# A change to a kernel

A Trainium2 kernel in Tile. Each change is traced through the code before it is run; then its result is given, and at the end why.

## The inputs

From the reference program:

~~~python
kernel_name = 'mk_metaformer_d1_conv_nchw384_9ec653'
~~~

The reference program's inputs, by name, type and shape:

~~~text
x: float32 [8, 384, 32, 32]
L0_conv_ln_w: float32 [384]
L0_conv_ln_b: float32 [384]
L0_conv_in_proj_w: float32 [1536, 384]
L0_conv_conv_w: float32 [768, 3]
L0_conv_conv_b: float32 [768]
L0_conv_x_proj_w: float32 [56, 768]
L0_conv_dt_proj_w: float32 [768, 24]
L0_conv_dt_proj_b: float32 [768]
L0_conv_A_log: float32 [768, 16]
L0_conv_D: float32 [768]
L0_conv_out_proj_w: float32 [384, 768]
L0_conv_mlp_w1: float32 [1536, 384]
L0_conv_mlp_b1: float32 [1536]
L0_conv_mlp_w2: float32 [384, 1536]
L0_conv_mlp_b2: float32 [384]
L0_ffn_W1: float32 [1536, 384]
L0_ffn_b1: float32 [1536]
L0_ffn_W2: float32 [384, 1536]
L0_ffn_b2: float32 [384]
~~~

## The kernel

This version passes the check below. Parts that the changes do not touch are left out, as marked.

~~~python
import heapq
from collections import Counter
from contextlib import ExitStack, contextmanager
import numpy as np
import concourse.bass as bass
import concourse.tile as tile
from concourse import mybir
from concourse._compat import with_exitstack
from concourse.masks import make_identity
F32 = mybir.dt.float32
AF = mybir.ActivationFunctionType
ALU = mybir.AluOpType
AX = mybir.AxisListType
PSUM = bass.MemoryType.PSUM
DRAM = bass.MemoryType.DRAM
P = 128
B, C, L = 8, 384, 1024
KC = C // P
DI = 768
KD = DI // P
NS = 16
R = 24
# ... lines 23 to 28 stand in the diff
DQ = P // SQ
NQUAD = NS // SQ
NJ = DI // DQ
DP = 2 * DQ
NP = DI // DP
G = P // DQ
TG = T // G
POOL_TILES = True
NUM_GROUPS = 5
GS_B = B // NUM_GROUPS
NQ = NUM_GROUPS * GS_B
# ... lines 40 to 45 left out
MM = 0.86
# ... lines 47 to 59 left out
def c_act(n):
    return 0.25 + n * 0.00084
def c_dve(n):
    return 0.19 + n * 0.00102
# ... lines 64 to 67 left out
class Clock:
    WINDOW, LOW, HIGH = 3.413, 0.4, 0.82
    def __init__(self):
        self.window, self.busy, self.slow = 0, 0.0, True
    def run(self, now, cost):
        while cost > 0:
# ... lines 74 to 77 left out
            step = min(cost, MM / 2)
# ... lines 79 to 82 left out
class Ring:
    def __init__(self, make, bufs):
        self.make = make
        self.free = [0.0] * bufs
        self.made, self.taken = Counter(), Counter()
class Piece:
    def __init__(self, ring, lane, shape, name):
        self.ring, self.lane, self.shape, self.name = ring, lane, shape, name
        self.index, self.real = ring.made[lane], None
# ... lines 92 to 99 stand in the diff
        self.real, self.parts = real, {}
    def __getitem__(self, part):
        return self, part
class Op:
    __slots__ = (
        "engine", "cost", "emit", "prio", "slack", "table", "size",
        "wants", "next", "ready", "tiles", "others", "settle",
    )
class Plan:
    ENGINES = ("PE", "ACT", "DVE", "POOL", "SP")
    def __init__(self):
        self.ops = []
        self.prio = (0,)
# ... lines 113 to 117 left out
    def add(self, engine, cost, emit, r=(), w=(), claim=(), table=None, size=0, others=None):
        op = Op()
        op.engine, op.cost, op.emit, op.table = engine, cost, emit, table
        op.others, op.settle = others or {}, None
        op.size, op.prio = size, (*self.prio, len(self.ops))
        op.next, op.ready, op.tiles = [], 0.0, []
        op.slack = SLACK if self.prio[0] < 0 else 0.0
        deps = set()
        def parts_of(t):
            t, part = t if isinstance(t, tuple) else (t, None)
            if t not in op.tiles:
                op.tiles.append(t)
                if t.ring is not None:
                    t.left += 1
            if part is None:
                if None not in t.parts:
                    t.parts[None] = [None, []]
                return list(t.parts.values())
            if part not in t.parts:
                whole = t.parts.get(None)
                t.parts[part] = [whole[0], list(whole[1])] if whole else [None, []]
            return [t.parts[part]]
        for t in claim:
            t.left += 1
            op.tiles.append(t)
        for t in r:
            for p in parts_of(t):
                if p[0] is not None:
                    deps.add(p[0])
                p[1].append(op)
        for t in w:
            for p in parts_of(t):
                if p[0] is not None:
                    deps.add(p[0])
                deps.update(p[1])
                p[0], p[1] = op, []
        deps.discard(op)
        op.wants = len(deps)
        for d in deps:
            d.next.append(op)
        self.ops.append(op)
        return op
    def run(self):
# ... lines 161 to 165 left out
        table, dma_free, clock = None, 0.0, Clock()
# ... lines 167 to 208 left out
        while left:
# ... lines 210 to 253 left out
            if op.table is not None and op.table != table:
                cost += LOAD_TABLE
                table = op.table
# ... lines 257 to 266 left out
            for n in op.next:
# ... lines 268 to 270 left out
                ) + (DRAIN if e == "PE" != n.engine else 0.0))
# ... lines 272 to 275 left out
class Layer:
    def __init__(self, ctx, tc, a, out):
        self.tc, self.nc, self.a, self.out = tc, tc.nc, a, out
        self.plan = Plan()
        def pool(name, **kw):
            return ctx.enter_context(tc.tile_pool(name=name, bufs=1, **kw))
        self.const = pool("const")
        sbuf, psum, dram = pool("sbuf"), pool("psum", space=PSUM), pool("dram", space=DRAM)
        def ring(tag, bufs, where=sbuf):
            def make(shape, name):
# ... lines 286 to 299 stand in the diff
        }
        def handed(name, shape):
            return Fixed(dram.tile(shape, F32, name=name))
        self.dram = {}
        for b in range(B):
            self.dram["dt", b] = handed(f"dt_d{b}", [DI, L])
            self.dram["dtx", b] = handed(f"dtx_d{b}", [KC, P, 2 * L])
            for name in ("xc", "z", "yg"):
                self.dram[name, b] = handed(f"{name}_d{b}", [KD, 2, P, T])
            self.dram["rows", b] = handed(f"rows_d{b}", [2 * NS, L])
            if b < NQ:
                self.dram["mid", b] = handed(f"mid_d{b}", [C, L])
                self.dram["y1", b] = handed(f"y1_d{b}", [P, KH, L])
        self.bin = {
            "W1": handed("bin_w1", [KH, P, KC, P]), "W2": handed("bin_w2", [KC, P, KH, P]),
        }
        self.constants()
        first = psum.tile([P, T], F32, tag="y", name="first", bufs=1)
        self.nc.tensor.matmul(
            first, self.ones, self.one.to_broadcast([P, T]), start=True, stop=True
        )
        self.plan.spare = self.piece("mm", [P, T], "spare")
        self.plan.fill = lambda: self.nc.tensor.matmul(
            self.plan.spare.real[:, : 2 * P], self.ones,
            self.one.to_broadcast([P, 2 * P]), start=True, stop=True,
# ... lines 325 to 330 stand in the diff
        one, self.eps_m, self.eps_f = (small[:, i : i + 1] for i in range(3))
        for at, value in ((one, 1.0), (self.eps_m, E1 * E2), (self.eps_f, E_FFN)):
            nc.vector.memset(at, value)
        self.one, self.ones = one, one.to_broadcast([P, P])
        self.ident = ident = const.tile([P, P], F32, name="ident")
        make_identity(nc, ident)
        self.fold = const.tile([P, DQ], F32, name="fold")
        nc.vector.tensor_reduce(
            self.fold, ident.rearrange("p (d n) -> p d n", n=SQ), AX.X, ALU.add
        )
        self.join = const.tile([P, DP + 2 * NS], F32, name="join")
        nc.vector.memset(self.join, 0.0)
        for at, of, k in ((0, 0, R), (DQ, 0, R), (DP, DQ, 2 * NS)):
# ... lines 344 to 350 stand in the diff
            return v
        names = ("ln_w", "ln_b", "mlp_b2", "b2", "conv_b", "dt_proj_b", "D", "D_pair", "mlp_b1", "b1")
        sizes = [KC] * 4 + [KD] * 3 + [NP] + [KH] * 2
        vecs, at = vec("vecs", sum(sizes)), 0
        parts = {}
        for name, k in zip(names, sizes):
            parts[name], at = vecs[:, at : at + k], at + k
        self.ln_w, self.ln_b, self.mlp_b2, self.b2 = (parts[n] for n in names[:4])
        self.conv_b, self.dt_b, self.d_unit, self.d_pair = (parts[n] for n in names[4:8])
        self.mlp_b1, self.b1 = parts["mlp_b1"], parts["b1"]
        self.conv_w = const.tile([P, KD, 3], F32, name="conv_w")
        nc.scalar.dma_start(self.conv_w, a["conv_w"])
        self.a_neg = const.tile([P, NJ * NQUAD], F32, name="a_neg")
# ... lines 364 to 366 left out
    def load(self, to, view, src, r=(), size=0, cost=0.4):
        self.plan.add(
            "SP", cost, lambda: self.nc.sync.dma_start(view(to.real), src), r=r, w=[to],
            size=size,
        )
    def store(self, dst, frm, view, w, size, cost=0.4):
        t = frm[0] if isinstance(frm, tuple) else frm
        self.plan.add(
            "SP", cost, lambda: self.nc.sync.dma_start(dst, view(t.real)), r=[frm], w=w,
            size=size,
        )
    def rows_moved(self, t, parts, move, r, w):
        n = P // len(parts)
        for i, mem in enumerate(parts):
            self.plan.add(
                "SP", 0.35, lambda i=i, mem=mem: move(t.real[i * n : (i + 1) * n, :], mem),
                r=r, w=w(i), size=4 * n * T,
            )
    def weights(self, ring, k, src, r=()):
        w = self.piece(ring, [P, k, P], ring)
        self.load(w, lambda t: t, src, r=r, size=4 * P * k * P, cost=0.34)
        return w
    def matmuls(self, p, w, t, k0, n, start, stop, r, claim, w0=0):
# ... lines 390 to 396 stand in the diff
    def mm3(self, w, t, r, claim, name):
        p = self.piece("mm", [P, T], name)
        self.matmuls(p, w, t, 0, KC, True, True, r, claim)
        return p
    def act(self, out, in_, func, cost, r, w, table=None, **kw):
        self.plan.add(
            "ACT", cost,
            lambda: self.nc.scalar.activation(out(), in_(), func, **{
                k: v() if callable(v) else v for k, v in kw.items()
            }),
            r=r, w=w, table=table,
        )
    def affine(self, out, in_, r, w, bias=0.0, scale=1.0, n=T, pool=False):
        nc = self.nc
        plain = isinstance(bias, float) and isinstance(scale, float)
# ... lines 412 to 429 left out
    def norm(self, t, eps, scale):
        nc, add = self.nc, self.plan.add
# ... lines 432 to 443 left out
        def spread(src, name):
            p = self.piece("mm", [P, T], name)
            def emit():
                for g in range(G):
                    one = self.ident[:, g * DQ : g * DQ + 1].to_broadcast([P, P])
# ... lines 449 to 454 left out
        mean = self.piece("rstd", [P, TG], "mean")
        self.affine(lambda: mean.real, lambda: p_sum.real, [p_sum], [mean], scale=-1.0 / C, n=TG)
        p_mean = spread(mean, "p_mean")
        add("DVE", c_dve(KC * T), lambda: nc.vector.tensor_add(
            t.real, t.real, p_mean.real.unsqueeze(1).to_broadcast([P, KC, T])
        ), r=[p_mean], w=[t])
# ... lines 461 to 464 left out
        self.act(
            lambda: rstd.real, lambda: p_var.real, AF.Sqrt, c_act(TG), r=[p_var], w=[rstd],
            table="sqrt", bias=eps, scale=scale,
        )
        add("DVE", 0.93, lambda: nc.vector.reciprocal(rstd.real, rstd.real), w=[rstd])
        p_r = spread(rstd, "p_r")
        add("DVE", c_dve(KC * T), lambda: nc.vector.tensor_mul(
            t.real, t.real, p_r.real.unsqueeze(1).to_broadcast([P, KC, T])
        ), r=[p_r], w=[t])
    def s1(self, b):
        nc, a, add = self.nc, self.a, self.plan.add
        halo = self.piece("halo", [P, KD, 2], "halo")
        r_t, r_w, r_z, r_x = ("t_n", "w_b", "yg", "hid") if b == 1 else (
# ... lines 478 to 489 stand in the diff
            with self.plan.lane(14 if b == 1 else 4):
                self.load(t, lambda x: x, src, size=4 * P * KC * T)
                self.norm(t, self.eps_m, (1.0 + E2) / C)
                for k in range(KC):
                    self.affine(
                        lambda k=k: t.real[:, k, :], lambda k=k: t.real[:, k, :], [], [t[k]],
                        self.ln_b[:, k : k + 1], self.ln_w[:, k : k + 1], pool=True,
# ... lines 497 to 522 stand in the diff
                    self.affine(
                        lambda m=m: halo.real[:, m, :], lambda pm=pm: pm.real[:, T - 2 :], [pm],
                        [halo[m]], n=2,
                    )
# ... lines 527 to 550 stand in the diff
            def low(w=w, xc=xc, p_dbc=p_dbc):
                for k in range(KC):
# ... lines 553 to 559 stand in the diff
            self.affine(lambda dbc=dbc: dbc.real, lambda p_dbc=p_dbc: p_dbc.real, [p_dbc], [dbc])
            p_all = self.piece("mm", [P, T], "p_all")
            n_all = DP + 2 * NS
            add("PE", MM, lambda dbc=dbc, p_all=p_all: nc.tensor.matmul(
                p_all.real[:n_all, :], self.join, dbc.real, start=True, stop=True
            ), r=[dbc], w=[p_all])
            self.affine(
                lambda dbc=dbc: dbc.real[:n_all, :], lambda p_all=p_all: p_all.real[:n_all, :],
                [p_all], [dbc],
# ... lines 569 to 575 stand in the diff
                else:
                    w, before = self.weights(r_w, KC, a["dt_proj_w"][1]), w
                ws = [w, w] if k % KC != 2 else [before, w]
                pds = [self.piece("mm", [P, T], "p_dt") for _ in range(2)]
                def two(k=k, pds=pds, dbc=dbc, ws=ws):
                    for i in range(2):
                        rows = slice(i * DQ, (i + 1) * DQ)
                        nc.tensor.matmul(
# ... lines 584 to 617 stand in the diff
            self.scan(b, None, None)
    def scan(self, b, half, state):
        nc, add = self.nc, self.plan.add
        rows = self.dram["rows", b]
        both = range(2)
        halves = both if half is None else (half,)
        cols = slice(0, L) if half is None else HALVES[half]
        n = cols.stop - cols.start
        wide = L // n
        def load(to, view, src, r, size):
            self.plan.add("SP", 0.53, lambda: nc.sync.dma_start(view(), src), r=r, w=[to],
                          size=size)
        def quad_rows(i):
            r = self.piece(f"bc{i}", [P, n], f"bc{i}")
            src = rows.real[i * SQ : (i + 1) * SQ, cols].unsqueeze(0).to_broadcast([DQ, SQ, n])
            load(r, lambda: r.real, src, [rows[h] for h in halves], 4 * P * n)
            return r
        per_p = G // wide
        b_q, c_q = {}, {}
        for m in range(KC * per_p):
            p, r0 = m // per_p, m % per_p * wide
            py = self.piece("y", [P, T], "py")
            tiles = [[(2 * p + i, r0)] for i in both] if half is None else [
                [(2 * p + i, r0 + x) for i in both] for x in both]
            def rows_of(d, p=p, r0=r0):
                if half is None:
# ... lines 644 to 654 stand in the diff
            self.act(lambda py=py: py.real, lambda xr=xr: xr.real, AF.Identity, c_act(T),
                     r=[xr], w=[py], scale=skip[:, m : m + 1])
            dtxs = self.piece("dtx_r", [P, wide, n, 2], "dtx_r")
            d = self.dram["dtx", b]
            at = 2 * cols.start
            for x in range(wide):
                src = d.real[p, r0 + x :: G, at : at + 2 * n].unsqueeze(1)
                load(dtxs[x], lambda x=x, t=dtxs: t.real[:, x].rearrange("p n i -> p (n i)"),
                     src.to_broadcast([DQ, SQ, 2 * n]), [d[p, h] for h in halves], 8 * P * n)
            dts = []
            d = self.dram["dt", b]
            for groups in tiles:
                r = self.piece("dt_r", [P, wide, n], "dt_r")
# ... lines 668 to 680 stand in the diff
                )
                batch.append((q, u))
                if len(batch) < BATCH:
                    continue
                def sums(py=py, batch=batch):
                    for q, u in batch:
                        parts = [u.real[:, 0, h, i] for i in both for h in HALVES] if (
                            half is None) else [u.real[:, x, :, i] for i in both for x in both]
                        for g, hc in enumerate(parts):
                            nc.tensor.matmul(
                                py.real[g * DQ : (g + 1) * DQ, :], self.fold, hc,
                                start=False, stop=(q == NQUAD - 1), skip_group_check=True,
                            )
                with self.plan.lane(-1):
                    add("PE", SWITCH + BATCH * MM, sums, r=[u for _, u in batch], w=[py])
                batch = []
            zr = unit("z")
# ... lines 698 to 704 stand in the diff
                zr.real, py.real, zr.real
            ), r=[py], w=[zr])
            d = self.dram["yg", b]
            self.rows_moved(zr, rows_of(d), lambda at, mem: nc.sync.dma_start(mem, at),
                            r=[zr], w=lambda i, m=m: [d[h, m, i] for h in halves])
    def on_pool(self, q, m):
        return q % 2 == 0 or (q == 1 and m % 4 == 0)
    def scan_pair(self, u, cols, n, dts, dtxs, bq, cq, state, half, on_pool):
        nc, add = self.nc, self.plan.add
        wide = len(cols[0])
        parts = [[u[0], u[1]]] if wide == 1 else [[u[0]], [u[1]]]
        def product(t, x, row):
            nc.gpsimd.tensor_mul(
                u.real[:, x], t.real[:, x], row.real.unsqueeze(2).to_broadcast([P, n, 2])
            )
        for x in range(wide):
            add("POOL", c_pair(2 * n), lambda x=x: product(dtxs, x, bq), r=[dtxs[x], bq],
                w=parts[x])
        for t, mine in enumerate(cols):
            da = self.piece("da", [P, wide, n], "da")
            dt_r = dts[t]
            for i, col in enumerate(mine):
                self.act(
# ... lines 728 to 730 left out
                    scale=self.a_neg[:, col : col + 1],
# ... lines 732 to 734 left out
            to = (lambda i: in_u(i)) if on_pool else (
# ... lines 736 to 749 left out
                    add("POOL", 0.2, lambda t=t, kept=kept: nc.gpsimd.tensor_copy(
                        kept(), u.real[:, t, n - 1, :]), r=[u[t]], w=keep)
# ... lines 752 to 765 left out
        if on_pool:
            for x in range(wide):
                add("POOL", c_pair(2 * n), lambda x=x: product(u, x, cq), r=[cq], w=parts[x])
    def s3(self, b):
        nc, a, add = self.nc, self.a, self.plan.add
        yg_d = self.dram["yg", b]
        for half, cols in enumerate(HALVES):
            t2 = self.piece("t_b", [P, KC, T], "t2")
            if b == B - 1:
                yg = self.last_yg[half]
                late = []
                for m in range(KC):
                    w = self.weights("w6_n" if m == KC - 1 else "w6", KD, a["out_proj_last"][m],
                                     r=[yg[KC]])
                    pm = self.piece("mm", [P, T], "p_out")
                    self.matmuls(pm, w, yg, 0, KD - 1, True, False,
# ... lines 782 to 792 stand in the diff
                    self.matmuls(pm, w, yg, KD - 1, 1, False, True, [yg[KD - 1]], [t2], KD - 1)
# ... lines 794 to 822 stand in the diff
                    )
                ), r=[po], w=[res])
                if b < NQ:
                    mid = self.dram["mid", b]
# ... lines 827 to 838 stand in the diff
        gs = n_out // NUM_GROUPS
        used = NUM_GROUPS * gs
        w_d = self.bin[name]
        src = self.a[name].rearrange("(k p) m -> p k m", p=P)
        by_columns = n_out > T
        pieces = [
            (slice(0, kt), slice(i, i + T)) if by_columns else
            (slice(i // T, i // T + KC * T // n_out), slice(0, n_out))
            for i in (range(0, n_out, T) if by_columns else range(0, kt * T, KC * T * T // n_out))
        ]
        def loaded(ks, ms):
# ... lines 850 to 856 stand in the diff
                pm = self.piece("mm", [P, ms.stop - ms.start], "p_sums")
            def total(ks=ks, w=w, pm=pm):
                for k in range(ks.start, ks.stop):
                    nc.tensor.matmul(
                        pm.real, self.ones, w.real[:, k - ks.start, :],
                        start=(k == 0), stop=(k == kt - 1),
# ... lines 863 to 878 stand in the diff
            def sign(w=w, m0=m0, n=n):
                for g in range(NUM_GROUPS):
                    lo, hi = max(g * gs - m0, 0), min((g + 1) * gs - m0, n)
                    if lo < hi:
                        wg = w.real[:, :, lo:hi]
                        nc.scalar.activation(wg, wg, AF.Sign, bias=mean.real[:, g : g + 1])
            add("ACT", c_act(KC * T) + 0.6, sign, r=[mean], w=[w])
            if m0 + n == used < n_out:
                add("POOL", 0.12, lambda w=w, n=n: nc.gpsimd.memset(w.real[:, :, n:], 0.0), w=[w])
            for m in range(ms.start // P, ms.stop // P):
                self.store(
                    w_d.real[m, :, ks, :], w,
                    lambda t, m=m, m0=m0: t[:, :, m * P - m0 : (m + 1) * P - m0],
                    [w_d[ks.start, m]], 4 * P * (ks.stop - ks.start) * P,
                )
    def quant_scale(self, mx, n):
        nc, add = self.nc, self.plan.add
# ... lines 896 to 898 left out
        add("DVE", 0.17, lambda: nc.vector.tensor_reduce(m1.real, mx.real, AX.X, ALU.max),
            r=[mx[k] for k in range(n)], w=[m1])
        self.act(lambda: diag.real, lambda: self.ident, AF.Identity, c_act(P), r=[m1], w=[diag],
                 scale=lambda: m1.real)
        add("PE", 0.25, lambda: nc.tensor.matmul(
            p_max.real, self.ones, diag.real, start=True, stop=True
        ), r=[diag], w=[p_max])
        def scale():
# ... lines 907 to 915 left out
    def clip(self, view, n, parts, q):
        self.plan.add("POOL", 0.13 + n * 0.0009, lambda: self.nc.gpsimd.tensor_scalar(
            view(), view(), q.real[:, 2:3], q.real[:, 1:2], ALU.min, ALU.max
        ), r=[q], w=parts)
    def ffn(self, b):
        nc, add = self.nc, self.plan.add
        y1_d, mid = self.dram["y1", b], self.dram["mid", b]
        mx = self.piece("small", [P, KH * 2], "mx1")
        tn = []
        for half, cols in enumerate(HALVES):
            t = self.piece("t_n", [P, KC, T], "tn")
            src = mid.real[:, cols].rearrange("(k p) l -> p k l", p=P)
            with self.plan.lane(6):
                self.load(t, lambda x: x, src, r=[mid[half, m] for m in range(KC)],
                          size=4 * P * KC * T)
                self.norm(t, self.eps_f, 1.0 / C)
            tn.append(t)
        w_d = self.bin["W1"]
        need = list(w_d.parts)
        for m in range(KH):
            w = self.weights("w_b", KC, w_d.real[m], r=[w_d[p] for p in need if p[1] == m])
            for h, cols in enumerate(HALVES):
                y = self.piece("res", [P, T], "y1")
                pm = self.mm3(w, tn[h], [tn[h]], [y], "p_y1")
                self.affine(
                    lambda y=y: y.real, lambda pm=pm: pm.real, [pm], [y], self.b1[:, m : m + 1]
                )
                k = 2 * m + h
                add("DVE", 0.67, lambda y=y, k=k: nc.vector.tensor_reduce(
                    mx.real[:, k : k + 1], y.real, AX.X, ALU.max, apply_absolute_value=True
                ), r=[y], w=[mx[k]])
                self.store(y1_d.real[:, m, cols], y, lambda t: t, [y1_d[h, m]], 4 * P * T)
        q1 = self.quant_scale(mx, KH * 2)
        mx2 = self.piece("small", [P, KC * 2], "mx2")
        w_d = self.bin["W2"]
# ... lines 951 to 973 stand in the diff
                    lambda m=m, yh=yh: yh.real[:, m, :], lambda pm=pm: pm.real, [pm], [yh[m]],
                    self.b2[:, m : m + 1],
                )
                k = 2 * m + h
                add("DVE", 0.67, lambda m=m, yh=yh, k=k: nc.vector.tensor_reduce(
                    mx2.real[:, k : k + 1], yh.real[:, m, :], AX.X, ALU.max,
                    apply_absolute_value=True,
                ), r=[yh[m]], w=[mx2[k]])
        q2 = self.quant_scale(mx2, KC * 2)
        for h, cols in enumerate(HALVES):
            yh = y2[h]
            parts = [yh[m] for m in range(KC)]
            self.act(lambda yh=yh: yh.real, lambda yh=yh: yh.real, AF.Identity, c_act(KC * T),
                     r=[q2], w=parts, scale=lambda: q2.real[:, 0:1])
            add("POOL", 0.13 + KC * T * 0.0009, lambda yh=yh: nc.gpsimd.tensor_scalar(
                yh.real, yh.real, Q_HI, Q_LO, ALU.min, ALU.max
            ), w=parts)
            for m in range(KC):
                rows = slice(m * P, (m + 1) * P)
                x1 = self.piece("res", [P, T], "x1")
                self.load(x1, lambda x: x, mid.real[rows, cols], r=[mid[h, m], q2],
                          size=4 * P * T)
                add("POOL", c_pool(T), lambda m=m, yh=yh, x1=x1: nc.gpsimd.tensor_add(
                    x1.real, x1.real, yh.real[:, m, :]
                ), r=[yh[m]], w=[x1])
                self.store(self.out[b][rows, cols], x1, lambda x: x, [], 4 * P * T)
    def write_down(self):
        plan = self.plan
# ... lines 1002 to 1036 left out
    rows = np.zeros((DP, DI), xw.dtype)
# ... lines 1038 to 1078 left out
~~~

## The check

Each version is built for the chip and then run in the instruction-level simulator with its race detector on. The run must end, and the outputs must be finite and agree with the reference within bounds. A version can fail by a data race, a semaphore race, a deadlock, NaN or inf, wrong values, a read of memory that it has not written, or a refusal by the build. The simulator fills memory that was never written with NaN and refuses most reads of bytes that still belong to an earlier tile. Tile gives a tile its slot at its first write; tiles of one tag take their slots in the order in which the code first writes them, while other ready work may be reordered; a deadlock over slots is found when the kernel is built.

## Change 1, to the kernel above

~~~diff
--- before.py
+++ after.py
@@ -23,6 +23,7 @@
 HID = 1536
 KH = HID // P
 HK = KH // 2
+PER = 2
 T = 512
 HALVES = [slice(0, T), slice(T, L)]
 SQ = 4
@@ -92,8 +93,17 @@
         ring.made[lane] += 1
         self.left, self.last = 0, 0.0
         self.parts = {}
+    def at(self, k):
+        return self.real[:, k, :]
     def __getitem__(self, part):
         return self, part
+class Split:
+    def __init__(self, make, n, per):
+        self.pieces, self.per = [make() for _ in range(n // per)], per
+    def at(self, k):
+        return self.pieces[k // self.per].real[:, k % self.per, :]
+    def __getitem__(self, k):
+        return self.pieces[k // self.per][k % self.per]
 class Fixed:
     ring = None
     def __init__(self, real):
@@ -286,14 +296,14 @@
                 return where.tile(shape, F32, tag=tag, name=name, bufs=bufs)
             return Ring(make, bufs)
         self.rings = {
-            "front": ring("front", 2), "t_f": ring("t_f", 2), "w_f": ring("w_f", 3),
+            "front": ring("front", 7), "t_f": ring("t_f", 2), "w_f": ring("w_f", 3),
             "dbc": ring("dbc", 1), "halo": ring("halo", 2),
-            "dt_r": ring("dt_r", 3), "dtx_r": ring("dtx_r", 2), "u": ring("u", 4),
+            "dt_r": ring("dt_r", 3), "dtx_r": ring("dtx_r", 2), "u": ring("u", 3),
             "xr": ring("xr", 1), "zr": ring("zr", 1), "state": ring("state", 1),
             **{f"bc{i}": ring(f"bc{i}", 1) for i in range(2 * NQUAD)},
             "da": ring("da", 2, psum), "y": ring("y", 1, psum),
-            "yg": ring("yg", 1), "hid": ring("hid", 2), "t_b": ring("t_b", 1), "w_b": ring("w_b", 3),
-            "w6": ring("w6", 2), "w6_n": ring("w6_n", 2), "res": ring("res", 2),
+            "yg": ring("yg", 3), "hid": ring("hid", 6), "t_b": ring("t_b", 1), "w_b": ring("w_b", 3),
+            "w6": ring("w6", 2), "w6_n": ring("w6_n", 2), "res": ring("res", 4),
             "t_n": ring("t_n", 2), "small": ring("small", 5),
             "mm": ring("mm", 3, psum), "sq": ring("sq", 1),
             "rstd": ring("rstd", 2),
@@ -325,6 +335,8 @@
         )
     def piece(self, ring, shape, name):
         return Piece(self.rings[ring], self.plan.prio[0], shape, name)
+    def split(self, ring, n, name):
+        return Split(lambda: self.piece(ring, [P, PER, T], name), n, PER)
     def constants(self):
         nc, a, const = self.nc, self.a, self.const
         small = const.tile([P, 3], F32, name="small")
@@ -344,7 +356,7 @@
             nc.vector.tensor_add(
                 self.join[:, at : at + k], ident[:, of : of + k], ident[:, DP + of : DP + of + k]
             )
-        self.edge = const.tile([P, KD, 2], F32, name="edge")
+        self.edge, self.edged = const.tile([P, KD, 3], F32, name="edge"), Fixed(None)
         def vec(name, k):
             v = const.tile([P, k], F32, name=f"v_{name}")
             nc.scalar.dma_start(v, a[name])
@@ -390,7 +402,7 @@
         def emit():
             for k in range(n):
                 self.nc.tensor.matmul(
-                    p.real, w.real[:, w0 + k, :], t.real[:, k0 + k, :],
+                    p.real, w.real[:, w0 + k, :], t.at(k0 + k),
                     start=start and k == 0, stop=stop and k == n - 1,
                 )
         self.plan.add("PE", n * MM, emit, r=[w, *r], w=[p], claim=claim)
@@ -478,12 +490,18 @@
             "t_f", "w_f", "front", "front")
         def by_pair(name, half, t):
             d = self.dram[name, b]
-            self.store(d.real[:, half].rearrange("k p l -> p k l"), t, lambda x: x, [d[half]],
-                       4 * P * KD * T)
-        def tiled(name, half, t):
-            d = self.dram[name, b]
-            to = d.real[:, HALVES[half]].rearrange("(k p) l -> p k l", p=P)
-            self.store(to, t, lambda x: x, [d[half]], 4 * P * KD * T)
+            for p, piece in enumerate(t.pieces):
+                to = d.real[p * PER : (p + 1) * PER, half].rearrange("k p l -> p k l")
+                self.plan.add(
+                    "SP", 0.4, lambda to=to, piece=piece: self.nc.sync.dma_start(to, piece.real),
+                    r=[piece[k] for k in range(PER)], w=[d[half, p]], size=4 * P * PER * T,
+                )
+        def in_place(t, func, table):
+            parts = [t[k] for k in range(KD)]
+            for p, piece in enumerate(t.pieces):
+                mine = parts[p * PER : (p + 1) * PER]
+                self.act(lambda piece=piece: piece.real, lambda piece=piece: piece.real, func,
+                         c_act(PER * T), r=parts if p == 0 else mine, w=mine, table=table)
         def normed(half):
             t = self.piece(r_t, [P, KC, T], "t")
             src = a["x"][b][:, HALVES[half]].rearrange("(k p) l -> p k l", p=P)
@@ -497,26 +515,24 @@
                     )
             return t
         def gate(half, t):
-            z = self.piece(r_z, [P, KD, T], "z")
+            z = self.split(r_z, KD, "z")
             for m in range(KD):
                 w = self.weights(r_w, KC, a["in_proj_w"][KD + m])
-                pm = self.mm3(w, t, [t[k] for k in range(KC)], [z], "p_z")
+                pm = self.mm3(w, t, [t[k] for k in range(KC)], [z.pieces[m // PER]], "p_z")
                 self.affine(
-                    lambda m=m, z=z: z.real[:, m, :], lambda pm=pm: pm.real, [pm], [z[m]]
-                )
-            all_z = [z[m] for m in range(KD)]
-            self.act(lambda z=z: z.real, lambda z=z: z.real, AF.Silu, c_act(KD * T),
-                     r=[], w=all_z, table="silu")
-            by_pair("z", half, z[0])
+                    lambda m=m, z=z: z.at(m), lambda pm=pm: pm.real, [pm], [z[m]]
+                )
+            in_place(z, AF.Silu, "silu")
+            by_pair("z", half, z)
         for half, cols in enumerate(HALVES):
             t = normed(half)
-            xc = self.piece(r_x, [P, KD, T], "xc")
+            xc = self.split(r_x, KD, "xc")
             for m in range(KD):
                 w = self.weights(r_w, KC, a["in_proj_w"][m])
-                pm = self.mm3(w, t, [t[k] for k in range(KC)], [xc], "p_in")
+                pm = self.mm3(w, t, [t[k] for k in range(KC)], [xc.pieces[m // PER]], "p_in")
                 tap = [self.conv_w[:, m, j : j + 1] for j in range(3)]
                 self.affine(
-                    lambda m=m, xc=xc: xc.real[:, m, :], lambda pm=pm: pm.real, [pm], [xc[m]],
+                    lambda m=m, xc=xc: xc.at(m), lambda pm=pm: pm.real, [pm], [xc[m]],
                     self.conv_b[:, m : m + 1], tap[2],
                 )
                 if half == 0:
@@ -527,24 +543,26 @@
                 for s in (1, 2):
                     add("DVE", c_dve(T) + 0.06, lambda m=m, xc=xc, pm=pm, s=s, tap=tap: (
                         nc.vector.scalar_tensor_tensor(
-                            xc.real[:, m, s:], pm.real[:, : T - s], tap[2 - s],
-                            xc.real[:, m, s:], ALU.mult, ALU.add,
+                            xc.at(m)[:, s:], pm.real[:, : T - s], tap[2 - s],
+                            xc.at(m)[:, s:], ALU.mult, ALU.add,
                         )
                     ), r=[pm], w=[xc[m]])
             if half:
-                def edge(xc=xc):
-                    tmp = self.edge
-                    for s in (1, 2):
-                        tp = tmp[:, :, :s]
-                        w = self.conv_w[:, :, 2 - s : 3 - s].to_broadcast([P, KD, s])
-                        nc.gpsimd.tensor_mul(tp, halo.real[:, :, 2 - s :], w)
-                        nc.gpsimd.tensor_add(xc.real[:, :, :s], xc.real[:, :, :s], tp)
-                add("POOL", 1.5, edge, r=[halo[m] for m in range(KD)],
-                    w=[xc[m] for m in range(KD)])
+                def edge():
+                    e, one = self.edge[:, :, :2], self.edge[:, :, 2:]
+                    w = self.conv_w
+                    nc.gpsimd.tensor_mul(e, halo.real, w[:, :, :1].to_broadcast([P, KD, 2]))
+                    nc.gpsimd.tensor_mul(one, halo.real[:, :, 1:], w[:, :, 1:2])
+                    nc.gpsimd.tensor_add(e[:, :, :1], e[:, :, :1], one)
+                add("POOL", 0.9, edge, r=[halo[m] for m in range(KD)], w=[self.edged])
+                for p, piece in enumerate(xc.pieces):
+                    add("POOL", 0.25, lambda p=p, piece=piece: nc.gpsimd.tensor_add(
+                        piece.real[:, :, :2], piece.real[:, :, :2],
+                        self.edge[:, p * PER : (p + 1) * PER, :2],
+                    ), r=[self.edged], w=[piece[k] for k in range(PER)])
             all_m = [xc[m] for m in range(KD)]
-            self.act(lambda xc=xc: xc.real, lambda xc=xc: xc.real, AF.Silu, c_act(KD * T),
-                     r=[], w=all_m, table="silu")
-            by_pair("xc", half, xc[0])
+            in_place(xc, AF.Silu, "silu")
+            by_pair("xc", half, xc)
             p_dbc = self.piece("mm", [P, T], "p_dbc")
             dbc = self.piece("dbc", [P, T], "dbc")
             w = self.weights(r_w, KC, a["x_proj_w"])
@@ -553,7 +571,7 @@
                     for i in range(2):
                         nc.tensor.matmul(
                             p_dbc.real[i * DP : (i + 1) * DP, :],
-                            w.real[:, k, i * DP : (i + 1) * DP], xc.real[:, i * KC + k, :],
+                            w.real[:, k, i * DP : (i + 1) * DP], xc.at(i * KC + k),
                             start=(k == 0), stop=(k == KC - 1),
                         )
             add("PE", 0.26 + KC * MM, low, r=[w, *all_m], w=[p_dbc], claim=[dbc])
@@ -569,7 +587,7 @@
             )
             d = self.dram["rows", b]
             self.store(d.real[:, cols], dbc, lambda x: x[DP:n_all, :], [d[half]], 4 * 2 * NS * T)
-            dt = self.piece(r_x, [P, KD, T], "dt")
+            dt = self.split(r_x, KD, "dt")
             for k in range(0, KD, 2):
                 if k % KC != 2:
                     w = self.weights(r_w, KC, a["dt_proj_w"][k // KC])
@@ -584,34 +602,35 @@
                             pds[i].real, ws[i].real[rows, (k + i) % KC, :], dbc.real[rows, :],
                             start=True, stop=True,
                         )
-                add("PE", MM + 0.2, two, r=[dbc, *dict.fromkeys(ws)], w=pds, claim=[dt])
+                add("PE", MM + 0.2, two, r=[dbc, *dict.fromkeys(ws)], w=pds, claim=[dt.pieces[k // PER]])
                 for i in range(2):
                     self.affine(
-                        lambda k=k + i, dt=dt: dt.real[:, k, :], lambda pd=pds[i]: pd.real,
+                        lambda k=k + i, dt=dt: dt.at(k), lambda pd=pds[i]: pd.real,
                         [pds[i]], [dt[k + i]], self.dt_b[:, k + i : k + i + 1],
                     )
-            self.act(lambda dt=dt: dt.real, lambda dt=dt: dt.real, AF.Softplus, c_act(KD * T),
-                     r=[], w=[dt[k] for k in range(KD)], table="softplus")
+            in_place(dt, AF.Softplus, "softplus")
             d = self.dram["dtx", b]
             for p in range(KC):
                 dtx = self.piece("sq", [P, T, 2], "dtx")
-                two = slice(2 * p, 2 * p + 2)
-                add("POOL", 2.35, lambda two=two, dtx=dtx, xc=xc, dt=dt: nc.gpsimd.tensor_mul(
-                    dtx.real.rearrange("p n i -> p i n"), xc.real[:, two, :], dt.real[:, two, :]
+                add("POOL", 2.35, lambda p=p, dtx=dtx, xc=xc, dt=dt: nc.gpsimd.tensor_mul(
+                    dtx.real.rearrange("p n i -> p i n"), xc.pieces[p].real, dt.pieces[p].real
                 ), r=[xc[2 * p], xc[2 * p + 1], dt[2 * p], dt[2 * p + 1]], w=[dtx])
                 self.store(d.real[p, :, half * L : (half + 1) * L], dtx,
                            lambda x: x.rearrange("p n i -> p (n i)"), [d[p, half]], 4 * P * L)
-            all_dt = [dt[k] for k in range(KD)]
             d = self.dram["dt", b]
-            self.plan.add("SP", 0.4, lambda d=d, dt=dt, cols=cols: nc.sync.dma_start(
-                d.real[:, cols].rearrange("(k p) l -> p k l", p=P), dt.real
-            ), r=all_dt, w=[d[half]], size=4 * P * KD * T)
+            for p, piece in enumerate(dt.pieces):
+                to = d.real[p * PER * P : (p + 1) * PER * P, cols]
+                self.plan.add(
+                    "SP", 0.4, lambda to=to, piece=piece: nc.sync.dma_start(
+                        to.rearrange("(k p) l -> p k l", p=P), piece.real
+                    ), r=[piece[k] for k in range(PER)], w=[d[half, p]], size=4 * P * PER * T,
+                )
             gate(half, t)
     def s2(self, b):
         if b in (0, B - 1):
             state = self.piece("state", [P, NJ * NQUAD], "state")
             if b == B - 1:
-                self.last_yg = [self.piece("front", [P, KD, T], "yg") for _ in range(2)]
+                self.last_yg = [self.split("front", KD, "yg") for _ in range(2)]
             for half in range(2):
                 self.scan(b, half, state)
         else:
@@ -644,11 +663,11 @@
                     all_rows, at = d.real.rearrange("k h p l -> (k h p) l"), 4 * p * P + r0
                     return [all_rows[at : at + G * P - G + 1 : G, :]]
                 return [d.real[2 * p + i, half, r0 + x :: G, :] for i in both for x in both]
-            def unit(name):
+            def unit(name, p=p):
                 r = self.piece(f"{name[0]}r", [P, T], f"{name[0]}r")
                 d = self.dram[name, b]
                 self.rows_moved(r, rows_of(d), lambda at, mem: nc.sync.dma_start(at, mem),
-                                r=[d[h] for h in halves], w=lambda i: [r[i]])
+                                r=[d[h, p] for h in halves], w=lambda i: [r[i]])
                 return r
             skip = self.d_pair if half is None else self.d_unit
             xr = unit("xc")
@@ -668,13 +687,13 @@
                 for i, (k, g) in enumerate(groups):
                     src = d.real[k * P + g : (k + 1) * P : G, cols].unsqueeze(1)
                     load(r[i], lambda i=i, r=r: r.real[:, i, :],
-                         src.to_broadcast([DQ, SQ, n]), [d[h] for h in halves], 4 * P * n)
+                         src.to_broadcast([DQ, SQ, n]), [d[h, p] for h in halves], 4 * P * n)
                 dts.append(r)
             batch = []
             for q in range(NQUAD):
                 if q not in b_q:
                     b_q[q], c_q[q] = quad_rows(q), quad_rows(NQUAD + q)
-                u = self.piece("u", [P, wide, n, 2], "u")
+                u = dtxs if q == NQUAD - 1 else self.piece("u", [P, wide, n, 2], "u")
                 self.scan_pair(
                     u, [[(k * G + g) * NQUAD + q for k, g in groups] for groups in tiles],
                     n, dts, dtxs, b_q[q], c_q[q], state, half, self.on_pool(q, m),
@@ -698,7 +717,7 @@
             if b == B - 1:
                 yg = self.last_yg[half]
                 add("DVE", c_dve(T), lambda m=m, py=py, zr=zr, yg=yg: nc.vector.tensor_mul(
-                    yg.real[:, m, :], py.real, zr.real
+                    yg.at(m), py.real, zr.real
                 ), r=[py, zr], w=[yg[m]])
                 continue
             add("DVE", c_dve(T), lambda py=py, zr=zr: nc.vector.tensor_mul(
@@ -782,11 +801,16 @@
                                  [yg[k] for k in range(KD - 1)], [t2])
                     late.append((w, pm))
             else:
-                yg = self.piece("yg", [P, KD, T], "yg")
-                parts = [yg_d[half, m, i] for m in range(NP) for i in range(G)
-                         if (half, m, i) in yg_d.parts]
-                self.load(yg, lambda t: t, yg_d.real[:, half].rearrange("k p l -> p k l"),
-                          r=parts, size=4 * P * KD * T)
+                yg = self.split("yg", KD, "yg")
+                for p, piece in enumerate(yg.pieces):
+                    src = yg_d.real[p * PER : (p + 1) * PER, half].rearrange("k p l -> p k l")
+                    self.plan.add(
+                        "SP", 0.4, lambda piece=piece, src=src: nc.sync.dma_start(piece.real, src),
+                        r=[yg_d[part] for part in yg_d.parts if part is not None
+                           and part[0] == half and part[1] // (NP // KC) == p],
+                        w=[piece[k] for k in range(PER)], claim=yg.pieces[p:],
+                        size=4 * P * PER * T,
+                    )
             for m in range(KC):
                 if b == B - 1:
                     w, pm = late[m]
@@ -794,29 +818,25 @@
                 else:
                     w = self.weights("w6", KD, a["out_proj_w"][m])
                     pm = self.piece("mm", [P, T], "p_out")
-                    self.matmuls(pm, w, yg, 0, KD, True, True, [yg], [t2])
+                    self.matmuls(pm, w, yg, 0, KD, True, True, [yg[k] for k in range(KD)], [t2])
                 self.affine(
                     lambda m=m, t2=t2: t2.real[:, m, :], lambda pm=pm: pm.real, [pm], [t2[m]]
                 )
-            gs = [self.piece("hid", [P, HK, T], "g") for _ in range(2)]
+            g = self.split("hid", KH, "g")
             for h in range(KH):
-                g, k = gs[h // HK], h % HK
                 w = self.weights("w_b", KC, a["mlp_w1"][h])
-                pm = self.mm3(w, t2, [t2[m] for m in range(KC)], gs[h // HK :], "p_h")
+                pm = self.mm3(w, t2, [t2[m] for m in range(KC)], g.pieces[h // PER :], "p_h")
                 self.affine(
-                    lambda k=k, g=g: g.real[:, k, :], lambda pm=pm: pm.real, [pm], [g[k]],
+                    lambda h=h, g=g: g.at(h), lambda pm=pm: pm.real, [pm], [g[h]],
                     self.mlp_b1[:, h : h + 1],
                 )
-                if k == HK - 1:
-                    self.act(
-                        lambda g=g: g.real, lambda g=g: g.real, AF.Gelu, c_act(HK * T),
-                        r=[], w=[g[k] for k in range(HK)], table="gelu",
-                    )
+                if h % HK == HK - 1:
+                    self.gelu(g, h + 1 - HK)
             for m in range(KC):
                 rows = slice(m * P, (m + 1) * P)
                 res = self.piece("res", [P, T], "res")
-                self.load(res, lambda t: t, a["x"][b, rows, cols], r=[gs[1][0]], size=4 * P * T)
-                po = self.mlp_out(lambda i, m=m: a["mlp_w2"][m, i], "w6", gs, [res], "p_o")
+                self.load(res, lambda t: t, a["x"][b, rows, cols], r=[g[HK]], size=4 * P * T)
+                po = self.mlp_out(lambda i, m=m: a["mlp_w2"][m, i], "w6", g, [res], "p_o")
                 add("DVE", c_dve(T), lambda m=m, res=res, po=po: (
                     nc.vector.scalar_tensor_tensor(
                         res.real, po.real, self.mlp_b2[:, m : m + 1], res.real, ALU.add, ALU.add
@@ -827,12 +847,21 @@
                     self.store(mid.real[rows, cols], res, lambda t: t, [mid[half, m]], 4 * P * T)
                 else:
                     self.store(self.out[b, rows, cols], res, lambda t: t, [], 4 * P * T)
-    def mlp_out(self, src, ring, gs, claim, name, r=()):
+    def gelu(self, g, k0, r=(), **kw):
+        parts = [g[k] for k in range(k0, k0 + HK)]
+        for i in range(0, HK, PER):
+            piece = g.pieces[(k0 + i) // PER]
+            mine = parts[i : i + PER]
+            self.act(lambda piece=piece: piece.real, lambda piece=piece: piece.real, AF.Gelu,
+                     c_act(PER * T), r=[*r, *(parts if i == 0 else mine)], w=mine, table="gelu", **kw)
+    def mlp_out(self, src, ring, g, claim, name, r=()):
         po = self.piece("mm", [P, T], name)
-        for i, g in enumerate(gs):
+        for i in range(2):
             w = self.weights(ring, HK, src(i), r=r)
-            need = [g[k] for k in range(HK)]
-            self.matmuls(po, w, g, 0, HK, i == 0, i == 1, need, claim)
+            for k in range(0, HK, PER):
+                need = [g[i * HK + k + j] for j in range(PER)]
+                self.matmuls(po, w, g, i * HK + k, PER, i + k == 0, i * HK + k + PER == KH, need,
+                             claim, k)
         return po
     def binarise(self, name, kt, n_out):
         nc, add = self.nc, self.plan.add
@@ -850,7 +879,8 @@
             w = self.piece("t_b", [P, ks.stop - ks.start, ms.stop - ms.start], "w")
             self.load(w, lambda t: t, src[:, ks, ms], size=4 * P * KC * T)
             return w
-        sums = self.piece("yg", [P, n_out], "sums")
+        sums = self.piece("small", [P, NUM_GROUPS, 2], "sums")
+        add("DVE", 0.1, lambda: nc.vector.memset(sums.real, 0.0), w=[sums])
         for ks, ms in pieces:
             w = loaded(ks, ms)
             if ks.start == 0:
@@ -863,16 +893,20 @@
                     )
             add("PE", (ks.stop - ks.start) * MM, total, r=[w], w=[pm])
             if ks.stop == kt:
-                add("ACT", 0.59, lambda ms=ms, pm=pm: nc.scalar.copy(sums.real[:, ms], pm.real),
-                    r=[pm], w=[sums])
+                def by_group(ms=ms, pm=pm):
+                    for g in range(NUM_GROUPS):
+                        lo, hi = max(g * gs, ms.start), min((g + 1) * gs, ms.stop)
+                        if lo < hi:
+                            nc.vector.tensor_reduce(
+                                sums.real[:, g, int(lo > g * gs)].unsqueeze(1),
+                                pm.real[:, lo - ms.start : hi - ms.start], AX.X, ALU.add,
+                            )
+                add("DVE", 0.4 + c_dve(ms.stop - ms.start), by_group, r=[pm], w=[sums])
         mean = self.piece("small", [P, NUM_GROUPS], "mean")
         def means():
-            nc.vector.tensor_reduce(
-                mean.real, sums.real[:, :used].rearrange("p (g m) -> p g m", g=NUM_GROUPS),
-                AX.X, ALU.add,
-            )
+            nc.vector.tensor_reduce(mean.real, sums.real, AX.X, ALU.add)
             nc.vector.tensor_scalar_mul(mean.real, mean.real, -1.0 / (gs * kt * P))
-        add("DVE", c_dve(used) + 0.16, means, r=[sums], w=[mean])
+        add("DVE", 0.4, means, r=[sums], w=[mean])
         for ks, ms in pieces:
             w = loaded(ks, ms)
             m0, n = ms.start, min(ms.stop, used) - ms.start
@@ -951,23 +985,21 @@
         need = list(w_d.parts)
         y2 = []
         for h, cols in enumerate(HALVES):
-            gs = [self.piece("hid", [P, HK, T], "gf") for _ in range(2)]
-            for i, g in enumerate(gs):
-                parts = [g[k] for k in range(HK)]
-                add("SP", 0.45, lambda g=g, i=i, cols=cols: nc.sync.dma_start(
-                    g.real, y1_d.real[:, i * HK : (i + 1) * HK, cols]
-                ), r=[y1_d[k, m] for k in range(2) for m in range(KH)], w=parts,
-                    claim=gs[i:], size=4 * P * HK * T)
-                self.clip(lambda g=g: g.real, HK * T, parts, q1)
-                self.act(
-                    lambda g=g: g.real, lambda g=g: g.real, AF.Gelu, c_act(HK * T),
-                    r=[q1], w=parts, table="gelu", scale=lambda: q1.real[:, 0:1],
-                )
+            g = self.split("hid", KH, "gf")
+            for p, piece in enumerate(g.pieces):
+                parts = [piece[k] for k in range(PER)]
+                src = y1_d.real[:, p * PER : (p + 1) * PER, cols]
+                add("SP", 0.45, lambda piece=piece, src=src: nc.sync.dma_start(piece.real, src),
+                    r=[y1_d[h, p * PER + m] for m in range(PER)], w=parts,
+                    claim=g.pieces[p:], size=4 * P * PER * T)
+                self.clip(lambda piece=piece: piece.real, PER * T, parts, q1)
+            for k in (0, HK):
+                self.gelu(g, k, r=[q1], scale=lambda: q1.real[:, 0:1])
             yh = self.piece("t_n", [P, KC, T], "y2")
             y2.append(yh)
             for m in range(KC):
                 pm = self.mlp_out(
-                    lambda i, m=m: w_d.real[m][:, i * HK : (i + 1) * HK, :], "w6_n", gs, [yh], "p_y2",
+                    lambda i, m=m: w_d.real[m][:, i * HK : (i + 1) * HK, :], "w6_n", g, [yh], "p_y2",
                     r=[w_d[p] for p in need if p[1] == m],
                 )
                 self.affine(
~~~

### Trace

1. The hunks in order.
- `PER = 2`. `Piece.at` and class `Split` cut a [P, 6, 512] tile into three 4 KiB pieces.
- Rings: front 2→7, u 4→3, yg 1→3, hid 2→6, res 2→4.
- `edge` gains a third column, and `edged` is added.
- `matmuls` reads `t.at`.
- s1: `by_pair` stores under keys `[half, p]`, with `in_place` activations, split xc/z/dt, a new halo fix, and the dt store under `[half, p]`.
- scan: `unit` and the dt loads read `d[h, p]`. The last quad uses `u = dtxs`.
- s3: yg is loaded in three pieces with filtered dependencies. g is split, and `gelu` and `mlp_out` work by pieces.
- binarise: `sums` becomes [P, 5, 2] in `small`, reduced per group.
- ffn: `gf` is loaded and clipped in pieces.

2. Space. Front goes from 24 KiB to 28, u from 32 to 24, res from 4 to 8. yg stays at 12 and hid at 24. The net is zero, plus 32 bytes for `edge` with its padding. `small` already holds [P, 24], so [P, 5, 2] fits its slot. Does the yg slot still serve the old 6 KiB `sums`? That user is gone. Closed.

3. Halo arithmetic. The old code added halo[1]*w1 to column 0, then halo[0:2]*w0 to columns 0 and 1. The new code sets `e = halo*w0`, `one = halo[1]*w1`, and `e[:, :, :1] += one`. The value is the same. `self.edged` orders the three piece additions after `edge` and the next batch's `edge` after them. The operands are in SBUF, so GpSimd may read them.

4. `in_place`. For p=0, `r=parts` waits for all six affines. For p=1 and 2, `mine` is both read and written, and the self dependency is discarded. The stores read `piece[0]` and `piece[1]`, the same keys that `Split.__getitem__` returns (`k % self.per`). Closed by those keys.

5. Front slots in one half: xc takes 3, dt takes 3, and z takes one and then waits for xc pieces, which free after the dtx products and stores. Those need no z. At the last batch `last_yg` needs 6 of 7, likely after s1 has finished with the ring. No cycle shows here.

6. Last quad: `u = dtxs if q == NQUAD - 1`. Does q=3 overwrite dtxs before q=0, 1 and 2 have read it? Their products register as readers of `dtxs[x]`. The q=3 product has `w=parts[x]`, which includes part `x`, so `deps.update(p[1])` holds it back. At wide=1, part 1 starts with no writer, but the same op writes part 0. `sums` reads the whole tile, so all parts. The shape [P, wide, n, 2] is equal, and the elementwise in-place product uses identical addresses. With u cut to 3, even a batch of four would need three u slots plus dtxs. Closed.

7. `unit` and the dt loads. With half None, G=4 and per_p=4, so m=0..11 and p=m//4. With a half, wide=2 and per_p=2, so m=0..5 and p=m//2. Rows 2p and 2p+1 are exactly what `by_pair` piece p and dt piece p store. The keys `(h, p)` match in both modes.

8. s3 yg loads: `part[1] // (NP // KC) == p`. NP = 768/64 = 12 and NP//KC = 4. Who wrote the keys? `w=lambda i, m=m: [d[h, m, i] for h in halves]`. For b=1..6 (half None), m runs 0..11, so m//4 = p is right. For b=0, `if b in (0, B - 1)` scans by halves, and `range(KC * per_p)` is range(6). Do the keys still match the planes?
- m=0,1 write planes 0,1. m=2,3 write planes 2,3. m=4,5 write planes 4,5.
- Piece 0 depends on m=0..3, more than it needs.
- Piece 1 (planes 2,3) depends on m=4,5, the wrong tiles but later ones.
- Piece 2 (planes 4,5) looks for m//4 = 2, that is m=8..11. None exists, so its `r` is empty.
The removed code listed every m in range(NP) that was present, so it covered all six.

9. Does something else hold the piece 2 load back? Its only further conditions are its slot and slot order. Load 0 has `claim=yg.pieces[0:]` and so takes all three slots once m=0..3 have been stored. Load 2 then has `wants` zero and a slot already. Load 1 waits for m=4,5, but nothing links load 2 to load 1. The plan may issue load 2 while m=4 and m=5 are still scanning, which is several microseconds of ACT work each. SP has gaps in that time.

10. Does Tile restore the order? Tile derives dependencies from the emitted order. A load emitted before the stores becomes an earlier reader, and the stores then wait for it. So there is no race, and the load takes planes 4,5 of `yg_d0` before anyone wrote them. Each batch has its own DRAM tile, so no earlier data lies there. The simulator fills it with NaN.

11. What could hide this? The yg ring is also used by z of b=1, and lanes and the run loop are left out. If load 0 gets its slots only after m=5 has been stored, the order is right by luck. There are two windows, one per half, and the second comes late in the b=0 scan.

12. MLP pieces. `start` is true only at i=0, k=0, and `stop` only at i=1, k=4 (6+4+2 = 12). `w0=k` picks the weight plane inside the half load, and `t.at(i*HK + k)` the matching g plane. In `gelu`, the first call waits for all six parts. In ffn, `y1_d[h, p*PER+m]` matches the store key `[h, m]`, and the clip comes before the scale by `q1`, as before. Closed.

13. binarise. For W1, gs=307 and the cuts are at 512 and 1024. Group 1 (307–614) goes to idx 0 for 307–512 and idx 1 for 512–614. Group 3 (921–1228) splits at 1024. Other slots stay at the memset zero. No group spans three pieces. W2 has gs=76 and one column piece. The reads are PSUM on VectorE, one input each, and the results go to SBUF. Legal.

14. Weighing. The one fault found is the missing dependency of yg piece 2 for batch 0, which shows if the plan issues that load in either window. The other changes close. The forecast is NaN from unwritten DRAM planes 4,5. The alternative is a pass if slot pressure delays load 0 past the m=5 stores.

Verdict before the run: it produces NaN or inf (chance of passing: 33 in 100).

### Result

The version produced NaN or inf.

~~~text
NonfiniteError: yg_d0_70 has 131072 nan elements, 100%
~~~

## Trying a fix

Step 8 found it: 131072 elements are 2·128·512, one two-plane piece of batch 0's `yg_d`, wholly unwritten. Its pair 2 gets no dependency because `m` counts only to 5. The store knows its `p`, so keying by `p` repairs both scan modes.

~~~diff
--- before.py
+++ after.py
@@ -726,5 +726,5 @@
             d = self.dram["yg", b]
             self.rows_moved(zr, rows_of(d), lambda at, mem: nc.sync.dma_start(mem, at),
-                            r=[zr], w=lambda i, m=m: [d[h, m, i] for h in halves])
+                            r=[zr], w=lambda i, m=m, p=p: [d[h, p, m, i] for h in halves])
     def on_pool(self, q, m):
         return q % 2 == 0 or (q == 1 and m % 4 == 0)
@@ -808,5 +808,5 @@
                         "SP", 0.4, lambda piece=piece, src=src: nc.sync.dma_start(piece.real, src),
                         r=[yg_d[part] for part in yg_d.parts if part is not None
-                           and part[0] == half and part[1] // (NP // KC) == p],
+                           and part[0] == half and part[1] == p],
                         w=[piece[k] for k in range(PER)], claim=yg.pieces[p:],
                         size=4 * P * PER * T,
~~~

Each load now waits for every store of its plane pair: two tiles of four parts in batch 0, four tiles of one part in batches 1 to 6. No space changes. Load 0 becomes ready after m=1 and may claim three yg slots earlier, but the scan that feeds loads 1 and 2 needs no yg slot. Whole-length scans, the pieced MLP and the binarised path may still hide a second fault; a pass is more likely. Chance of passing: 75 in 100.

The patched version passed the check.

The pass confirms the cause: with keys that carry `p`, each yg load waits for the stores of its own two planes in both scan modes. The patch cures the fault and gives up no part of the change; in batch 0, load 0 even waits for fewer tiles. That it becomes ready after `m=1` is true of batch 0 alone; in batches 1 to 6 it waits for m=0..3, as before the patch. The patched version was not run on a chip. The forecast's earlier slot claim rests on the left-out run loop; the pass shows only that no deadlock followed.

## Why change 1 failed

The deciding rule comes from the code of `add`: its `deps` hold only earlier ops found under the part keys that it names (a tile named without a part stands for all of its keys). A DRAM tile of class `Fixed` has no ring, so no wait for a slot of its own makes up for a key that is missing. Before the change, one load per half named every stored key, so no arithmetic on `m` had to be right. A chip would be harmed too, because the same emitted order loads whatever bytes lie in that DRAM (not run).

The trace in hindsight. The forecast was right, and by the real cause. Step 8 decided it, and steps 9 and 10 carried the missing dependency to planes that were not yet written; these three hold. Steps 9 and 11 rested on the left-out run loop for whether the load would really be issued early. The failing run settles that doubt: slot pressure did not hide the gap in at least one half. Which half it was stays open. The patched version passes with only the key and its filter altered, which bears the cause out.

To carry over. When one dependency on a stored tensor is split into pieces chosen by arithmetic on part keys, list the keys that each writer mode produces (here 12 or 6 values of `m`). Check that every piece waits for all the writers of its own planes, by its keys or through ops that wait for them. A wait for further earlier writers, as load 0 had in batch 0, does not make its values wrong.
